# A change to a kernel

A Trainium2 kernel in Tile for eight cores. Each change is traced through the code before it is run; then its result is given, and at the end why.

## The inputs

From the reference program:

~~~python
kernel_name = 'mk_adj_preln_d1_adj_r2_7eca2c'
_drawn_inputs = setup_float32
def setup_float32(seed: int=0):
    np.random.seed(seed)
    _w = jnp.asarray
    def _rec_inputs():
        import jax
        import jax.numpy as jnp
        _gk = jax.random.key(0)
        x = -0.0002928 + 1 * jax.random.normal(jax.random.fold_in(_gk, 1), (8, 1024, 256), jnp.float32)
        _a = jax.random.bernoulli(jax.random.fold_in(_gk, 2), 0.00390625, (1024, 1024))
        _af = _a.astype(jnp.float32)
        adj = _af
        return (x, adj)
    x, adj = _rec_inputs()
    def _L0_gnn_setup():
        import jax, jax.numpy as jnp
        import numpy as np
        B, N, D, H = (4, 1024, 256, 8)
        HD = D // H
        key = jax.random.key(0)
        ks = jax.random.split(key, 10)
        x = jax.random.normal(ks[0], (B, N, D), dtype=jnp.float32)
        adj = (jax.random.uniform(ks[1], (N, N)) < 0.1).astype(jnp.float32)
        s = 1.0 / np.sqrt(D)
        Wq = jax.random.normal(ks[2], (D, D), dtype=jnp.float32) * s
        Wk = jax.random.normal(ks[3], (D, D), dtype=jnp.float32) * s
        Wv = jax.random.normal(ks[4], (D, D), dtype=jnp.float32) * s
        Wo = jax.random.normal(ks[5], (D, D), dtype=jnp.float32) * s
        bq = jnp.zeros((D,), jnp.float32)
        bk = jnp.zeros((D,), jnp.float32)
        bv = jnp.zeros((D,), jnp.float32)
        bo = jnp.zeros((D,), jnp.float32)
        return {'x': x, 'adj': adj, 'Wq': Wq, 'bq': bq, 'Wk': Wk, 'bk': bk, 'Wv': Wv, 'bv': bv, 'Wo': Wo, 'bo': bo}
    _L0_gnn_all = _L0_gnn_setup()
    _L0_gnn_in = {k: v for k, v in _L0_gnn_all.items() if k in ('Wq', 'bq', 'Wk', 'bk', 'Wv', 'bv', 'Wo', 'bo')}
    del _L0_gnn_all
    return {'x': x, 'adj': adj, 'L0_gnn_Wq': _L0_gnn_in['Wq'], 'L0_gnn_bq': _L0_gnn_in['bq'], 'L0_gnn_Wk': _L0_gnn_in['Wk'], 'L0_gnn_bk': _L0_gnn_in['bk'], 'L0_gnn_Wv': _L0_gnn_in['Wv'], 'L0_gnn_bv': _L0_gnn_in['bv'], 'L0_gnn_Wo': _L0_gnn_in['Wo'], 'L0_gnn_bo': _L0_gnn_in['bo']}
def setup_float32(seed=0):
    import zlib
    import numpy as np
    out = dict(_drawn_inputs(seed))
    spreads = {'L0_gnn_bq': (0.0, 0.664),
     'L0_gnn_bk': (0.0, 0.8),
     'L0_gnn_bv': (0.0, 0.1),
     'L0_gnn_bo': (0.0, 0.1)}
    factors = {}
    for name, (base, spread) in spreads.items():
        noise = np.random.default_rng([zlib.crc32(name.encode()), seed]).standard_normal(out[name].shape)
        drawn = base * np.exp(spread * noise) if base else spread * noise
        out[name] = jnp.asarray(drawn.astype(out[name].dtype))
    for name, factor in factors.items():
        out[name] = (out[name] * factor).astype(out[name].dtype)
    return out
def setup_inputs():
    return {k: jnp.asarray(v).astype(jnp.bfloat16) for k, v in setup_float32(0).items()}
~~~

## The kernel

This version passes the check below. Parts that the changes do not touch are left out, as marked.

~~~python
import math
import concourse.bass as bass
import concourse.tile as tile
from concourse import mybir
BF = mybir.dt.bfloat16
F32 = mybir.dt.float32
ACT = mybir.ActivationFunctionType
ALU = mybir.AluOpType
AX = mybir.AxisListType
N, D, H, HD = 1024, 256, 8, 32
NT = 8
EPS = 1e-5
SCALE = 1.0 / math.sqrt(HD)
CHUNKS = [(0, 2), (2, 2), (4, 2), (6, 1), (7, 1)]
VW = HD + 1
GROUPS = [(0,), (1,), (2,), (3,), (4,)]
EBUFS = 8
HORD = (0, 2, 1, 3)
ATS = [(0, 2), (2, 8)]
FLAG = 1
UZ = 18
QUIET = 24000
BIAS = 1500
SPLIT = 4
COLD = 5500
T0 = 6600
SAFE = 30.0
def input_shard_spec():
    cores = ("core_a", "core_b", "hbm")
    return {"x": (cores, None, None), "adj": (None, cores)}
def kernel(tc, ins, outs):
    nc = tc.nc
    out = outs[0]
    with tc.sbuf_pool(name="const", bufs=1) as cp:
        oki, kept = fast(tc, ins, out, cp)
        ok = nc.values_load(oki[:], min_val=0, max_val=1)
        with tc.If(ok == 0):
            fallback(tc, out, *kept)
class Task:
    def __init__(self, eng, dur, prio, fn, deps, ring=None, frees=None, fixed=None, flex=False, after=0, late=False):
        self.eng, self.dur, self.prio, self.fn, self.deps = eng, dur, prio, fn, deps
        self.ring, self.frees, self.fixed, self.flex, self.after = ring, frees, fixed, flex, after
        self.late = late
        self.end = None
def plan():
    steps = []
    for ci, (t0, nt) in enumerate(CHUNKS):
        kts = range(0, NT, 4 // nt)
        if ci == 0:
            steps += [(ci, t0, nt, hg, kt0) for kt0 in kts for hg in range(2)]
        else:
            steps += [(ci, t0, nt, hg, kt0) for hg in range(2) for kt0 in kts]
    ufirst = [2 * next(k for k, s in enumerate(steps) if s[0] == c) for c in range(len(CHUNKS))]
    return ufirst, 2 * len(steps), steps, None
def order(tasks):
    free = {"pe": 400, "act": 2300, "dve": 2200, "pool": 6800, "dma": 0, "sp": 8000}
    rings, ring_end, frees_left = [], {}, {}
    for t in tasks:
        if t.frees is not None:
            frees_left[t.frees] = frees_left.get(t.frees, 0) + 1
    todo, out, last_pe = list(tasks), [], 400
    def ready(t, eng):
        r = t.fixed if t.fixed is not None else 0
        for d in t.deps:
            if d.end is None:
                return None
            same = d.eng == eng
            r = max(r, d.end + (0 if d.eng == "dma" or eng == "act" == d.eng else 60 if same else 220 if d.eng == "pe" else 160) + t.after)
        if t.ring is not None and t.ring not in rings and len(rings) >= 2:
            old = rings[-2]
            if frees_left[old]:
                return None
            r = max(r, ring_end[old] + 160)
        return r
    while todo:
        best = None
        for t in todo:
            opts = [(t.eng, t.dur if not isinstance(t.dur, tuple) else t.dur[0])]
            if isinstance(t.eng, tuple):
                opts = list(zip(t.eng, t.dur))
            cand = None
            for eng, dur in opts:
                r = ready(t, eng)
                if r is None:
                    break
                s = max(r, free[eng])
                wait = s + dur + (BIAS if eng == "dve" and len(opts) > 1 else 0)
                if cand is None or wait < cand[3]:
                    cand = (s, eng, dur, wait)
            if cand and (best is None or (cand[0], t.prio) < (best[0], best[3].prio)):
                best = (*cand[:3], t)
        s, eng, dur, t = best
        if eng == "pe":
            n = int((s - free["pe"] - 100) // (210 if free["pe"] < COLD or t.late else 110))
            if n > 0:
                out.append((free["pe"], "gap", min(n, 40 if s < QUIET else 2)))
        t.eng = eng
        t.end = s + dur
        if eng != "dma":
            free[eng] = t.end
        if t.ring is not None and t.ring not in rings:
            rings.append(t.ring)
        if t.frees is not None:
            frees_left[t.frees] -= 1
            ring_end[t.frees] = max(ring_end.get(t.frees, 0), t.end)
        out.append((s, "task", t))
        todo.remove(t)
    out.sort(key=lambda e: e[0])
    return [(k, t) for _, k, t in out]
def fast(tc, ins, out, cp):
# ... lines 111 to 122 left out
    ):
        xs = cp.tile([128, NT, D], BF, name="xs")
        xv = x[0].rearrange("(t p) d -> p t d", p=128)
        W = {}
        for nm in ("Wq", "Wk", "Wv", "Wo"):
            W[nm] = cp.tile([128, 2, D], BF, name=nm)
        def loadw(eng, nm):
            eng.dma_start(out=W[nm][:], in_=ins["L0_gnn_" + nm].rearrange("(c p) e -> p c e", p=128))
        adjs = cp.tile([128, NT, 128], BF, name="adjs")
        av_ = adj.rearrange("(t p) k -> p t k", p=128)
        bqk = cp.tile([128, 3, 2], BF, name="bqk")
        bo = cp.tile([128, D], BF, name="bo")
        def loadb(eng, j, nm):
            eng.dma_start(out=bqk[:, j, :], in_=ins["L0_gnn_" + nm].rearrange("(c p) -> p c", p=128))
# ... lines 137 to 151 left out
        ident = cp.tile([128, 128], BF, name="ident")
        onesf = cp.tile([128, 128], BF, name="onesf")
        onesn = cp.tile([128, 128], BF, name="onesn")
# ... lines 155 to 159 left out
        KZ = cp.tile([128, 4, N], BF, name="KZ")
        zeros = cp.tile([128, 256], BF, name="zeros")
        nc.vector.memset(zeros[:], 0.0)
        nc.vector.memset(KZ[:, 0:2], 0.0)
        epst = cp.tile([128, 1], F32, name="epst")
        nc.gpsimd.memset(epst[:], EPS)
        expo = cp.tile([128, 4], F32, name="expo")
        nc.gpsimd.memset(expo[:], -0.5)
        bqk32 = cp.tile([128, 3, 2], F32, name="bqk32")
        V = cp.tile([128, NT, H, VW], BF, name="V")
        nc.gpsimd.memset(V[:, :, :, HD : HD + 1], 1.0)
        nc.gpsimd.memset(onesn[:], 1.0 / N)
        hsum = cp.tile([128, 2, 32], BF, name="hsum")
# ... lines 173 to 177 left out
        hT = cp.tile([128, 2, N], BF, name="hT")
        QT = cp.tile([128, 2, N], BF, name="QT")
        KT = cp.tile([128, 2, N], BF, name="KT")
        st = cp.tile([128, NT, 6], F32, name="st")
        mv = cp.tile([128, NT, 2], F32, name="mv")
        rstd = cp.tile([128, NT], F32, name="rstd")
        hn = cp.tile([128, NT, D], BF, name="hn")
        atm = [cp.tile([128, (b - a) * 128], BF, name=f"atm{a}") for a, b in ATS]
        ats = [cp.tile([128, NT, (b - a) * 128], BF, name=f"at{a}") for a, b in ATS]
        opened = {}
        lone = cp.tile([128, NT], F32, name="lone")
        diag = cp.tile([128, NT, 128], BF, name="diag")
        Vm = cp.tile([128, H * VW], BF, name="Vm")
        spare = [psA.tile([128, 512], F32, name="acc0")]
        tasks = []
        V_, S_, G_, T_ = "dve", "act", "pool", "pe"
        def add(eng, dur, prio, fn, deps=(), **kw):
            t = Task(eng, dur, prio, fn, [d for d in deps if d is not None], **kw)
            tasks.append(t)
            return t
        def due(u):
            return T0 + 920 * u
        def got(ns):
            return add("dma", 0, 0, None, fixed=ns)
        def busy(n):
            for _ in range(n):
                first = not begun
                begun.add(0)
                nc.tensor.matmul(
                    spare[0][:, 272:512], lhsT=zeros[:, 0:128], rhs=zeros[:, 0:240],
                    start=first, stop=False, skip_group_check=True,
                )
        begun = set()
        tens = {}
# ... lines 212 to 216 left out
        def bias32():
            nc.scalar.copy(bqk32[:, 0:2], bqk[:, 0:2])
        t_bias = add(S_, 100, due(0) - 1200, bias32, [b_in])
        t_stats, t_rstd, t_norm, t_h = {}, {}, {}, {}
        for p in range(4):
            base = due(4 * p) - 9500
            def stats(t):
                nc.vector.bn_stats(st[:, t, :], xs[:, t, :])
            def aggr(t):
                nc.vector.bn_aggr(mv[:, t, :], st[:, t, :])
            def rstd_(p):
                sl = slice(2 * p, 2 * p + 2)
                nc.scalar.activation(rstd[:, sl], mv[:, sl, 1], ACT.Ln, bias=epst[:])
                nc.scalar.activation(rstd[:, sl], rstd[:, sl], ACT.Exp, scale=-0.5)
            def rstd_pool(p):
                sl = slice(2 * p, 2 * p + 2)
                nc.gpsimd.tensor_scalar(rstd[:, sl], mv[:, sl, 1], EPS, None, ALU.add)
                nc.gpsimd.tensor_tensor(rstd[:, sl], rstd[:, sl], expo[:, 0:2], ALU.pow)
            def norm(t):
                nc.vector.tensor_scalar(
                    hn[:, t, :], xs[:, t, :], mv[:, t, 0:1], rstd[:, t : t + 1], ALU.subtract, ALU.mult
                )
            def flip(p, t):
                if t == 2 * p:
                    tens["pt", p] = psX.tile([128, 2, 256], BF, name="pt", tag="x")
                for kc in range(2):
                    nc.tensor.transpose(
                        tens["pt", p][:, kc, (t % 2) * 128 : (t % 2) * 128 + 128],
                        hn[:, t, kc * 128 : kc * 128 + 128], ident[:],
                    )
            def relu(p):
                nc.vector.tensor_scalar_max(hT[:, :, p * 256 : p * 256 + 256], tens.pop(("pt", p))[:], 0.0)
# ... lines 249 to 263 left out
        def proj_mm(key, p, nm, hg):
            if key not in tens:
                tens[key] = psX.tile([128, 2, 256], F32, name="ps_p", tag="x")
            for kc in range(2):
                nc.tensor.matmul(
                    tens[key][:, (nm, hg) != key[2], :], lhsT=W[nm][:, kc, hg * 128 : hg * 128 + 128],
                    rhs=hT[:, kc, p * 256 : p * 256 + 256], start=kc == 0, stop=kc == 1,
                )
        def proj_out(key, p, nm, hg, eng):
            dst, b = (QT, 0) if nm == "Wq" else (KT, 1)
            src = tens[key][:, (nm, hg) != key[2], :]
            cs = slice(p * 256, p * 256 + 256)
            if eng == V_:
                nc.vector.tensor_scalar_add(dst[:, hg, cs], src, bqk32[:, b, hg : hg + 1])
            else:
                nc.scalar.activation(dst[:, hg, cs], src, ACT.Identity, bias=bqk32[:, b, hg : hg + 1])
        def proj_both(key, p, nm):
            dst, b = (QT, 0) if nm == "Wq" else (KT, 1)
            nc.vector.tensor_tensor(
                dst[:, :, p * 256 : p * 256 + 256], tens[key][:],
                bqk32[:, b].unsqueeze(2).to_broadcast([128, 2, 256]), ALU.add,
            )
        def project(p, what, need, engs):
            key = ("proj", p, what[0])
            mms = [
# ... lines 289 to 304 left out
        ufirst, U, steps, hold = plan()
        for ci, p in ((1, 1), (2, 2), (3, 3)):
            project(p, (("Wq", 0), ("Wq", 1)), (due(ufirst[ci]) - 10000, due(ufirst[ci]) - 10000), None)
        def spread(hg, i):
            r = slice(32 * i, 32 * i + 32)
            nc.sync.dma_start(out=KZ[r, hg * 2 + i % 2, :], in_=KT[r, hg, :])
        t_z = {}
        for hg in range(2):
# ... lines 313 to 315 left out
        def projv_mm(p, j):
            if j == 0:
                tens["v", p] = psX.tile([128, 2, D], F32, name="ps_v", tag="x")
            t = 2 * p + j
            for kc in range(2):
                nc.tensor.matmul(
                    tens["v", p][:, j, :], lhsT=hT[:, kc, t * 128 : t * 128 + 128], rhs=W["Wv"][:, kc, :],
                    start=kc == 0, stop=kc == 1,
                )
        def projv_out(p):
            o = V[:, 2 * p : 2 * p + 2, :, 0:HD].rearrange("p t h d -> p (t h) d")
            nc.vector.tensor_copy(o, tens.pop(("v", p))[:].rearrange("p t (h d) -> p (t h) d", d=HD))
        for p in range(4):
            mm = [
                add(T_, 230, due(4 * p + 6), lambda p=p, j=j: projv_mm(p, j), [t_h[p], wv_in], ring=("v", p))
                for j in range(2)
            ]
            t_v[p] = add(V_, 600, due(4 * p + 7), lambda p=p: projv_out(p), mm, frees=("v", p))
        t_at, t_diag = {}, {}
        def adj_mm(j):
            t0, t1 = ATS[j]
            tens["at", j] = pa = psX.tile([128, t1 - t0, 128], BF, name="pa", tag="x")
            for t in range(t0, t1):
                nc.tensor.transpose(pa[:, t - t0, :], adjs[:, t, :], ident[:])
        def adj_out(j):
            nc.vector.tensor_copy(atm[j][:], tens.pop(("at", j))[:].rearrange("p t q -> p (t q)"))
        def adj_enter(j):
            block = tc.collective(
                replica_groups=[list(range(8))], shared_outs=[ats[j][:]], sems=1, stream=f"adj{j}"
            )
            opened["adj", j] = block, block.__enter__()
        def adj_share(j):
            block, cc = opened.pop(("adj", j))
            inc = cc.remote_dma_broadcast_einops(
                ats[j][:], atm[j][:], remote_sem=cc.sems[0], repeat="R p f -> S p R f"
            )
            cc.wait_inc(cc.sems[0], inc, acquire=[ats[j][:]])
            block.__exit__(None, None, None)
        def at_ap(k0, k1, t0, t1):
            j = int(t0 >= ATS[1][0])
            return ats[j][:, k0:k1, (t0 - ATS[j][0]) * 128 : (t1 - ATS[j][0]) * 128]
        def degree_mm(t0, nt):
            tens["deg", t0] = ps = psX.tile([128, nt], F32, name="ps_deg", tag="x")
            for j in range(nt):
                for kt in range(NT):
                    nc.tensor.matmul(
                        ps[:, j : j + 1], lhsT=at_ap(kt, kt + 1, t0 + j, t0 + j + 1)[:, 0, :], rhs=onesf[:, 0:1],
                        start=kt == 0, stop=kt == NT - 1,
                    )
        def degree_out(t0, nt):
            nc.vector.tensor_single_scalar(lone[:, t0 : t0 + nt], tens.pop(("deg", t0))[:], 0.0, ALU.is_equal)
        def degree_diag(t):
            nc.gpsimd.tensor_tensor(
                diag[:, t, :], ident[:], lone[:, t : t + 1].to_broadcast([128, 128]), ALU.mult
            )
        t_send = None
        for j, (t0, t1) in enumerate(ATS):
            en = add(G_, 300, -9000 + j, lambda j=j: adj_enter(j), [t_send])
            mm = add(T_, 70 * (t1 - t0), due(7 * j) - 4000, lambda j=j: adj_mm(j), [adj_in[j], ident_in], ring=("at", j))
            o = add(V_, 66 + 67 * (t1 - t0), due(7 * j) - 4000, lambda j=j: adj_out(j), [mm], frees=("at", j))
            t_send = add(G_, 300, due(7 * j) - 4000, lambda j=j: adj_share(j), [o, en])
            there = add("dma", 2900 if j == 0 else 6000, 0, None, [t_send])
            for t in range(t0, t1):
                t_at[t] = there
        for ci, (t0, nt) in enumerate(CHUNKS):
            need = due(ufirst[ci] + 9) if ci < 2 else due(ufirst[ci] - 5)
            mm = add(T_, 260 * nt, need, lambda t0=t0, nt=nt: degree_mm(t0, nt),
                     [t_at[t0]], ring=("deg", t0))
            o = add(V_, 75, need, lambda t0=t0, nt=nt: degree_out(t0, nt), [mm], frees=("deg", t0))
            for t in range(t0, t0 + nt):
                t_diag[t] = add(G_, 400, need, lambda t=t: degree_diag(t), [o])
        def mean_mm(part):
            if part == 0:
                tens["mean"] = psX.tile([128, H * VW], F32, name="ps_m", tag="x")
            for t in range(2 * part, 2 * part + 2):
                nc.tensor.matmul(
                    tens["mean"][:], lhsT=onesn[:], rhs=V[:, t].rearrange("p h d -> p (h d)"),
                    start=t == 0, stop=t == NT - 1,
                )
        mm = [
            add(T_, 240, due(18), lambda part=part: mean_mm(part), [t_v[p] for p in range(4)], ring="mean")
            for part in range(4)
        ]
        t_mean = add(V_, 340, due(19), lambda: nc.vector.tensor_copy(Vm[:], tens.pop("mean")[:]), mm, frees="mean")
        cb = cp.tile([128, D], F32, name="cb")
        bvb = cp.tile([128, 2, 128], BF, name="bvb")
        bo_in = got(8200)
        def bvb_():
            for c in range(2):
                nc.vector.tensor_scalar_mul(bvb[:, c, :], onesf[:], bqk32[:, 2, c : c + 1])
        def cb_mm():
            tens["cb"] = psX.tile([128, D], F32, name="psc", tag="x")
            for c in range(2):
                nc.tensor.matmul(tens["cb"][:], lhsT=bvb[:, c, :], rhs=W["Wo"][:, c, :], start=c == 0, stop=c == 1)
        t1 = add(G_, 130, due(20), lambda: nc.gpsimd.tensor_copy(bqk32[:, 2], bqk[:, 2]), [bo_in])
        t1 = add(V_, 300, due(21), bvb_, [t1])
        t1 = add(T_, 230, due(21), cb_mm, [t1, wo_in], ring="cb")
        t_cb = add(V_, 335, due(22), lambda: nc.vector.tensor_tensor(cb[:], tens.pop("cb")[:], bo[:], ALU.add), [t1],
                   frees="cb")
        sqr = cp.tile([128, 2, 2, N], BF, name="sqr")
        nrm = cp.tile([128, 1], BF, name="nrm")
        nrow = cp.tile([1, 2, 32], F32, name="nrow")
        bnd = cp.tile([1, 32], F32, name="bnd")
        okm = cp.tile([1, 1], F32, name="okm")
        okall = cp.tile([1, 8], F32, name="okall")
        okf = cp.tile([1, 1], F32, name="okf")
        oki = cp.tile([1, 1], mybir.dt.int32, name="oki")
        def guard_sq(i, hg, half):
            src = (QT, KT)[i]
            sl = slice(half * 512, half * 512 + 512)
            nc.gpsimd.tensor_tensor(sqr[:, i, hg, sl], src[:, hg, sl], src[:, hg, sl], ALU.mult)
        def guard_mm(j):
            i, half = divmod(j, 2)
            if j == 0:
                tens["g"] = psX.tile([128, 512], F32, name="ps_g", tag="x")
            for hg in range(2):
                nc.tensor.matmul(
                    tens["g"][32 * j : 32 * j + 32, :], lhsT=hsum[:, hg, :],
                    rhs=sqr[:, i, hg, half * 512 : half * 512 + 512], start=hg == 0, stop=hg == 1,
                    tile_position=(0, 32 * j), skip_group_check=True,
                )
        def guard_max():
            nc.vector.reduce_max(nrm[:], tens.pop("g")[:], axis=AX.X)
        def guard_row():
            tens["gb"] = ps = psX.tile([1, 128], F32, name="ps_b", tag="x")
            nc.tensor.matmul(ps[:], lhsT=nrm[:], rhs=ident[:], start=True, stop=True)
        def guard_bound():
            row = tens.pop("gb")[:].rearrange("o (i f h) -> o i h f", i=2, f=2)
            nc.vector.reduce_max(nrow[:], row, axis=AX.X)
            nc.vector.tensor_tensor(bnd[:], nrow[:, 0], nrow[:, 1], ALU.mult)
            nc.vector.reduce_max(okm[:], bnd[:], axis=AX.X)
        def guard_flag():
            nc.vector.tensor_single_scalar(okall[:], okall[:], (SAFE / SCALE) ** 2, ALU.is_le)
            nc.vector.tensor_reduce(okf[:], okall[:], axis=AX.X, op=ALU.min)
            nc.vector.tensor_copy(oki[:], okf[:])
        gm = []
        for i in (1, 0):
            for half in range(2):
                src = t_k if i == 1 else t_q
                gm += [
                    add(G_, 1107, due(26 if i == 1 else 36), lambda i=i, hg=hg, half=half: guard_sq(i, hg, half),
                        [src[p, hg] for p in (2 * half, 2 * half + 1)])
                    for hg in range(2)
                ]
        mm = [add(T_, 450, due(42), lambda j=j: guard_mm(j), gm, ring="g") for j in range(4)]
        t1 = add(V_, 600, due(42), guard_max, mm, frees="g")
        t1 = add(T_, 60, due(42), guard_row, [t1], ring="gb")
        t_ok = add(V_, 240, due(42), guard_bound, [t1], frees="gb")
        accs, Es = {(0, 0): spare[0]}, {}
        fresh = {(0, 0)}
        def scores(u):
            k, hp = divmod(u, 2)
            ci, t0, nt, hg, kt0 = steps[k]
            ktn, nq = 4 // nt, nt * 128
            qs = slice(t0 * 128, t0 * 128 + nq)
            tens["S", u] = S = psS.tile([128, 2, ktn, nq], F32, name="S", tag="s")
            for kj in range(ktn):
                for j in range(2):
                    kt = kt0 + kj
                    ks = slice(kt * 128, kt * 128 + 128)
                    if u >= UZ:
                        r, w, lhsT = 64 * j, 64, KZ[64 * j : 64 * j + 64, hg * 2 + hp, ks]
                    else:
                        r = 32 * HORD[hp * 2 + j]
                        w, lhsT = 32, KT[r : r + 32, hg, ks]
                    nc.tensor.matmul(
                        S[:, j, kj, :], lhsT=lhsT, rhs=QT[r : r + w, hg, qs], start=True, stop=True,
                        tile_position=(r, 0),
                    )
        def expo_(u):
            k, hp = divmod(u, 2)
            ci, t0, nt, hg, kt0 = steps[k]
            if hp == 0:
                Es[k] = ep.tile([128, 4, 4 // nt, nt * 128], BF, name="E")
            nc.scalar.activation(Es[k][:, 2 * hp : 2 * hp + 2], tens.pop(("S", u))[:], ACT.Exp, scale=SCALE)
        def masked(u, a, b, eng):
            k = u // 2
            ci, t0, nt, hg, kt0 = steps[k]
            ktn, nq = 4 // nt, nt * 128
            E = Es[k]
            am = at_ap(kt0, kt0 + ktn, t0, t0 + nt)
            if eng == G_:
                nc.gpsimd.tensor_tensor(E[:, a], E[:, a], am, ALU.mult)
            else:
                nc.vector.tensor_tensor(
                    E[:, a:b], E[:, a:b], am.unsqueeze(1).to_broadcast([128, b - a, ktn, nq]), ALU.mult
                )
        def attend(u):
            k, hp = divmod(u, 2)
            ci, t0, nt, hg, kt0 = steps[k]
            new = (ci, hg) not in accs
            if (ci, hg) in fresh:
                fresh.remove((ci, hg))
                new = True
            elif new:
                accs[ci, hg] = psA.tile([128, 512], F32, name=f"acc{hg}")
            acc = spare[0] = accs[ci, hg]
            for i in (2 * hp + 1, 2 * hp):
                for kj in range(4 // nt):
                    for q in range(nt):
                        o = q * 4 * VW + HORD[i] * VW
                        nc.tensor.matmul(
                            acc[:, o : o + VW], lhsT=Es[k][:, i, kj, q * 128 : q * 128 + 128],
                            rhs=V[:, kt0 + kj, hg * 4 + HORD[i], :], start=new, stop=False, skip_group_check=True,
                        )
                        new = False
        t_exp, t_att, t_fill = {}, {}, {}
        t_on = {}
        for u in range(U):
            k, hp = divmod(u, 2)
            ci, t0, nt, hg, kt0 = steps[k]
            kps = sorted({(kt0 + j) // 2 for j in range(4 // nt)})
            qps = sorted({(t0 + j) // 2 for j in range(nt)})
            deps = [t_k[p, hg] for p in kps] if u < UZ else [t_z[hg, HORD[2 * hp]], t_z[hg, HORD[2 * hp + 1]]]
            deps += [t_q[p, hg] for p in qps]
            if u >= 2:
                deps.append(t_exp[u - 2])
            t_fill[u] = add(T_, 390, due(u) - 9000, lambda u=u: scores(u), deps)
            deps = [t_fill[u]] + ([t_exp[u - 1]] if u else [])
            if hp == 0 and k >= EBUFS:
                deps += [t_att[2 * (k - EBUFS)], t_att[2 * (k - EBUFS) + 1]]
            t_exp[u] = add(S_, 904, due(u), lambda u=u: expo_(u), deps)
            amd = [t_at[t0]]
            late = 2500 if u < U - 8 else -4000 if u < U - 4 else -16000
            if hp == 0:
                ms = [
                    add((V_, G_) if u < U - 6 else V_, (335, 1107), due(u + 1) + late,
                        lambda e=V_, u=u: masked(u, 0, 1, e), [t_exp[u]] + amd, flex=True),
                    add(V_, 335, due(u + 1) + late, lambda u=u: masked(u, 1, 2, V_), [t_exp[u]] + amd),
                ]
            elif u % SPLIT == 1 and u < U - 6:
                ms = [
                    add((V_, G_), (335, 1107), due(u + 1) + late,
                        lambda e=V_, u=u: masked(u, 2, 3, e), [t_exp[u]] + amd, flex=True),
                    add(V_, 335, due(u + 1) + late, lambda u=u: masked(u, 3, 4, V_), [t_exp[u]] + amd),
                ]
            else:
                ms = [add(V_, 602, due(u + 1) + late, lambda u=u: masked(u, 2, 4, V_), [t_exp[u]] + amd)]
            vs = [t_v[p] for p in kps]
            t_att[u] = add(T_, 200, due(u + 2) + late + abs(late), lambda u=u: attend(u), ms + vs, late=u >= U - 3)
            t_att[u].acc = (ci, hg)
        def f1_mm(ci, hg):
            t0, nt = CHUNKS[ci]
            for q in range(nt):
                nc.tensor.matmul(
                    accs[ci, hg][:, q * 4 * VW : (q + 1) * 4 * VW], lhsT=diag[:, t0 + q, :],
                    rhs=Vm[:, hg * 4 * VW : (hg + 1) * 4 * VW], start=False, stop=True, skip_group_check=True,
                )
        def a4(ci, hg):
            nt = CHUNKS[ci][1]
            return accs[ci, hg][:, 0 : nt * 4 * VW].rearrange("p (q h d) -> p q h d", q=nt, d=VW)
        def f1_rec(ci, hg):
            rec = tens["rec", ci, hg] = wp.tile([128, CHUNKS[ci][1], 4], F32, name="rec")
            nc.vector.reciprocal(rec[:], a4(ci, hg)[:, :, :, HD])
        def f1_on(ci, hg):
            nt = CHUNKS[ci][1]
            on = tens["on", ci, hg] = wp.tile([128, nt, 4, HD], BF, name=f"on{hg}")
            nc.vector.tensor_tensor(
                on[:], a4(ci, hg)[:, :, :, 0:HD],
                tens.pop(("rec", ci, hg))[:].unsqueeze(3).to_broadcast([128, nt, 4, HD]), ALU.mult,
            )
        def f2_mm(ci, hg):
            nt = CHUNKS[ci][1]
            on = tens.pop(("on", ci, hg))
            pt = tens["ptO", ci, hg] = psX.tile([128, nt * 128], BF, name="ptO", tag="x")
            for q in range(nt):
                nc.tensor.transpose(
                    pt[:, q * 128 : q * 128 + 128], on[:, q].rearrange("p h d -> p (h d)"), ident[:]
                )
        def f2_out(ci, hg):
            oT = tens["oT", ci, hg] = wp.tile([128, CHUNKS[ci][1] * 128], BF, name=f"oT{hg}")
            nc.vector.tensor_copy(oT[:], tens.pop(("ptO", ci, hg))[:])
        group_of = {ci: g for g, cs in enumerate(GROUPS) for ci in cs}
        mines = {}
        def f3_mm(ci, q):
            tens["po", ci, q] = po = psX.tile([128, D], F32, name="po", tag="x")
            for hg in range(2):
                nc.tensor.matmul(
                    po[:], lhsT=tens["oT", ci, hg][:, q * 128 : q * 128 + 128], rhs=W["Wo"][:, hg, :],
                    start=hg == 0, stop=False,
                )
            nc.tensor.matmul(po[:], lhsT=ident[:], rhs=xs[:, CHUNKS[ci][0] + q, :], start=False, stop=True)
        def f3_out(ci, q):
            t = CHUNKS[ci][0] + q
            g = group_of[ci]
            g0 = CHUNKS[GROUPS[g][0]][0]
            nc.vector.tensor_tensor(mines[g][:, t - g0, :], tens.pop(("po", ci, q))[:], cb[:], ALU.add)
        def enter(g):
            every = cp.tile([128, 8, mines[g].shape[1], D], BF, name=f"every{g}")
            flag = [okall[:]] if g == FLAG else []
            block = tc.collective(replica_groups=[list(range(8))], shared_outs=[every[:]] + flag, sems=1, stream=g)
            opened[g] = block, block.__enter__(), every, flag
        def share(g):
            g0 = CHUNKS[GROUPS[g][0]][0]
            block, cc, every, flag = opened.pop(g)
            inc = cc.remote_dma_broadcast_einops(
                every[:], mines[g][:], remote_sem=cc.sems[0], repeat="R p t d -> S p R t d"
            )
            if flag:
                inc += cc.remote_dma_broadcast_einops(
                    okall[:], okm[:], remote_sem=cc.sems[0], repeat="R p f -> S p (R f)"
                )
            cc.wait_inc(cc.sems[0], inc, acquire=[every[:]] + flag)
            block.__exit__(None, None, None)
            gn = mines[g].shape[1]
            ov = out.rearrange("r (t p) d -> p r t d", p=128)
            for t in range(gn):
                nc.sync.dma_start(out=ov[:, :, g0 + t, :], in_=every[:, :, t, :])
        ready = {}
        before = None
        for ci, (t0, nt) in enumerate(CHUNKS):
            g = group_of[ci]
            if g not in mines:
                mines[g] = cp.tile([128, sum(CHUNKS[c][1] for c in GROUPS[g]), D], BF, name=f"mine{g}")
            last = ufirst[ci] + 16 // (2 // nt) - 1
            need = due(last + 4) - 12000
            t_o = []
            for hg in range(2):
                mine_att = [t for t in t_att.values() if t.acc == (ci, hg)]
                m = add(T_, 60 * nt + 50, need, lambda ci=ci, hg=hg: f1_mm(ci, hg),
                        mine_att + [t_mean] + [t_diag[t] for t in range(t0, t0 + nt)], late=ci == len(CHUNKS) - 1)
                r = add(V_, 110 * nt, need, lambda ci=ci, hg=hg: f1_rec(ci, hg), [m])
                on = add(V_, 170 * nt, need, lambda ci=ci, hg=hg: f1_on(ci, hg), [r])
                t_on[ci, hg] = on
                f = add(T_, 60 * nt + 50, need, lambda ci=ci, hg=hg: f2_mm(ci, hg), [on, ident_in], ring=("ptO", ci, hg),
                        late=ci == len(CHUNKS) - 1)
                t_o.append(add(V_, 70 + 130 * nt, need, lambda ci=ci, hg=hg: f2_out(ci, hg), [f],
                               frees=("ptO", ci, hg)))
            outs_ = []
            for q in range(nt):
                m = add(T_, 340, need, lambda ci=ci, q=q: f3_mm(ci, q), t_o + [wo_in], ring=("po", ci, q),
                        late=ci == len(CHUNKS) - 1)
                outs_.append(add(V_, 335, need, lambda ci=ci, q=q: f3_out(ci, q), [m, t_cb],
                                 frees=("po", ci, q)))
            ready.setdefault(g, []).extend(outs_)
            if ci == GROUPS[g][-1]:
                en = add(G_, 400, need - 5000, lambda g=g: enter(g), [t_att[last - 4], before])
                sh = add(G_, 600, need, lambda g=g: share(g), [en] + ready[g] + ([t_ok] if g == FLAG else []),
                         after=(3000, 3000, 1500, 800, 0)[g])
                before = sh
                if g == FLAG:
                    add(V_, 230, due(U - 6), guard_flag, [sh], after=9000)
        for t in t_att.values():
            ci, hg = t.acc
            if ci and (ci - 1, hg) in t_on:
                t.deps.append(t_on[ci - 1, hg])
        gap_at = 0
        busy(1)
        for kind, t in order(tasks):
            if kind == "gap":
                busy(t)
            elif t.fn:
                if t.flex:
                    t.fn(t.eng)
                else:
                    t.fn()
    return oki, (ats, QT, KT, V, xs, cb, W["Wo"], ident)
def fallback(tc, out, ats, QT, KT, V, xs, cb, Wo, ident):
    nc = tc.nc
# ... lines 675 to 679 left out
    ):
        mine = fp.tile([128, NT, D], BF, name="fmine")
        AT = fp.tile([128, NT, N], BF, name="AT")
        for a, (t0, t1) in zip(ats, ATS):
            nc.vector.tensor_copy(AT[:, :, t0 * 128 : t1 * 128], a[:])
        with tc.For_i(0, NT) as t:
            pm = fX.tile([128, NT, 128], BF, name="fpt")
            for kt in range(NT):
                nc.tensor.transpose(pm[:, kt, :], AT[:, kt, bass.ds(t * 128, 128)], ident[:])
            madd = fw.tile([128, NT, 128], F32, name="madd")
            nc.vector.tensor_scalar(madd[:], pm[:], 1.0, 1e9, ALU.subtract, ALU.mult)
            on = fw.tile([128, D], BF, name="fon")
            Qt = fw.tile([128, 2, 128], BF, name="fQ")
            nc.vector.tensor_copy(Qt[:], QT[:, :, bass.ds(t * 128, 128)])
            for h in range(H):
                r = 32 * (h % 4)
                S = fS.tile([128, N], F32, name="fS")
# ... lines 697 to 702 left out
                sm = fw.tile([128, N], F32, name="fsm")
# ... lines 704 to 706 left out
                mx = fw.tile([128, 1], F32, name="fmx")
                nc.vector.reduce_max(mx[:], sm[:], axis=AX.X)
                nc.vector.tensor_scalar_mul(mx[:], mx[:], -1.0)
                P = fw.tile([128, N], BF, name="fP")
                den = fw.tile([128, 1], F32, name="fden")
                nc.scalar.activation(P[:], sm[:], ACT.Exp, bias=mx[:], accum_out=den[:])
                nc.vector.reciprocal(den[:], den[:])
                pt = fX.tile([128, NT, 128], BF, name="fpt")
                for kt in range(NT):
                    nc.tensor.transpose(pt[:, kt, :], P[:, kt * 128 : kt * 128 + 128], ident[:])
                PT = fw.tile([128, NT, 128], BF, name="fPT")
                nc.vector.tensor_copy(PT[:], pt[:])
                o = fX.tile([128, HD], F32, name="fo")
# ... lines 720 to 724 left out
            po = fX.tile([128, 2, 128], BF, name="fpo")
            for hg in range(2):
                nc.tensor.transpose(po[:, hg, :], on[:, hg * 128 : hg * 128 + 128], ident[:])
            oT = fw.tile([128, 2, 128], BF, name="foT")
            nc.vector.tensor_copy(oT[:], po[:])
            pr = fX.tile([128, D], F32, name="fpr")
            for hg in range(2):
                nc.tensor.matmul(pr[:], lhsT=oT[:, hg, :], rhs=Wo[:, hg, :], start=hg == 0, stop=hg == 1)
            res = fw.tile([128, D], F32, name="fres")
# ... lines 734 to 738 left out
        every = fp.tile([128, 8, NT, D], BF, name="fevery")
        with tc.collective(replica_groups=[list(range(8))], shared_outs=[every[:]], sems=1) as cc:
            inc = cc.remote_dma_broadcast_einops(
                every[:], mine[:], remote_sem=cc.sems[0], repeat="R p t d -> S p R t d"
            )
            cc.wait_inc(cc.sems[0], inc, acquire=[every[:]])
        ov = out.rearrange("r (t p) d -> p r t d", p=128)
        for t in range(NT):
            nc.sync.dma_start(out=ov[:, :, t, :], in_=every[:, :, t, :])
~~~

## The check

Each version is built for the chip and then run in the instruction-level simulator with its race detector on. The run must end, and the outputs must be finite and agree with the reference within bounds. A version can fail by a data race, a semaphore race, a deadlock, NaN or inf, wrong values, a read of memory that it has not written, or a refusal by the build. The simulator fills memory that was never written with NaN and refuses most reads of bytes that still belong to an earlier tile. Tile gives a tile its slot at its first write; tiles of one tag take their slots in the order in which the code first writes them, while other ready work may be reordered; a deadlock over slots is found when the kernel is built.

## Change 1, to the kernel above

~~~diff
--- before.py
+++ after.py
@@ -11,9 +11,8 @@
 NT = 8
 EPS = 1e-5
 SCALE = 1.0 / math.sqrt(HD)
-CHUNKS = [(0, 2), (2, 2), (4, 2), (6, 1), (7, 1)]
+CHUNKS = [(0, 256), (256, 256), (512, 256), (768, 128), (896, 64), (960, 64)]
 VW = HD + 1
-GROUPS = [(0,), (1,), (2,), (3,), (4,)]
 EBUFS = 8
 HORD = (0, 2, 1, 3)
 ATS = [(0, 2), (2, 8)]
@@ -36,6 +35,9 @@
         ok = nc.values_load(oki[:], min_val=0, max_val=1)
         with tc.If(ok == 0):
             fallback(tc, out, *kept)
+def blocks(ci):
+    r0, nq = CHUNKS[ci]
+    return [(r // 128, r % 128, min(nq, 128)) for r in range(r0, r0 + nq, 128)]
 class Task:
     def __init__(self, eng, dur, prio, fn, deps, ring=None, frees=None, fixed=None, flex=False, after=0, late=False):
         self.eng, self.dur, self.prio, self.fn, self.deps = eng, dur, prio, fn, deps
@@ -44,12 +46,12 @@
         self.end = None
 def plan():
     steps = []
-    for ci, (t0, nt) in enumerate(CHUNKS):
-        kts = range(0, NT, 4 // nt)
+    for ci, (r0, nq) in enumerate(CHUNKS):
+        kts = range(0, NT, 512 // nq)
         if ci == 0:
-            steps += [(ci, t0, nt, hg, kt0) for kt0 in kts for hg in range(2)]
+            steps += [(ci, r0, nq, hg, kt0) for kt0 in kts for hg in range(2)]
         else:
-            steps += [(ci, t0, nt, hg, kt0) for hg in range(2) for kt0 in kts]
+            steps += [(ci, r0, nq, hg, kt0) for hg in range(2) for kt0 in kts]
     ufirst = [2 * next(k for k, s in enumerate(steps) if s[0] == c) for c in range(len(CHUNKS))]
     return ufirst, 2 * len(steps), steps, None
 def order(tasks):
@@ -351,15 +353,15 @@
             )
             cc.wait_inc(cc.sems[0], inc, acquire=[ats[j][:]])
             block.__exit__(None, None, None)
-        def at_ap(k0, k1, t0, t1):
-            j = int(t0 >= ATS[1][0])
-            return ats[j][:, k0:k1, (t0 - ATS[j][0]) * 128 : (t1 - ATS[j][0]) * 128]
+        def at_ap(k0, k1, r0, r1):
+            j = int(r0 >= ATS[1][0] * 128)
+            return ats[j][:, k0:k1, r0 - ATS[j][0] * 128 : r1 - ATS[j][0] * 128]
         def degree_mm(t0, nt):
             tens["deg", t0] = ps = psX.tile([128, nt], F32, name="ps_deg", tag="x")
             for j in range(nt):
                 for kt in range(NT):
                     nc.tensor.matmul(
-                        ps[:, j : j + 1], lhsT=at_ap(kt, kt + 1, t0 + j, t0 + j + 1)[:, 0, :], rhs=onesf[:, 0:1],
+                        ps[:, j : j + 1], lhsT=at_ap(kt, kt + 1, (t0 + j) * 128, (t0 + j + 1) * 128)[:, 0, :], rhs=onesf[:, 0:1],
                         start=kt == 0, stop=kt == NT - 1,
                     )
         def degree_out(t0, nt):
@@ -377,7 +379,7 @@
             there = add("dma", 2900 if j == 0 else 6000, 0, None, [t_send])
             for t in range(t0, t1):
                 t_at[t] = there
-        for ci, (t0, nt) in enumerate(CHUNKS):
+        for ci, (t0, nt) in enumerate([(0, 2), (2, 2), (4, 2), (6, 1), (7, 1)]):
             need = due(ufirst[ci] + 9) if ci < 2 else due(ufirst[ci] - 5)
             mm = add(T_, 260 * nt, need, lambda t0=t0, nt=nt: degree_mm(t0, nt),
                      [t_at[t0]], ring=("deg", t0))
@@ -465,9 +467,9 @@
         fresh = {(0, 0)}
         def scores(u):
             k, hp = divmod(u, 2)
-            ci, t0, nt, hg, kt0 = steps[k]
-            ktn, nq = 4 // nt, nt * 128
-            qs = slice(t0 * 128, t0 * 128 + nq)
+            ci, r0, nq, hg, kt0 = steps[k]
+            ktn = 512 // nq
+            qs = slice(r0, r0 + nq)
             tens["S", u] = S = psS.tile([128, 2, ktn, nq], F32, name="S", tag="s")
             for kj in range(ktn):
                 for j in range(2):
@@ -484,16 +486,16 @@
                     )
         def expo_(u):
             k, hp = divmod(u, 2)
-            ci, t0, nt, hg, kt0 = steps[k]
+            ci, r0, nq, hg, kt0 = steps[k]
             if hp == 0:
-                Es[k] = ep.tile([128, 4, 4 // nt, nt * 128], BF, name="E")
+                Es[k] = ep.tile([128, 4, 512 // nq, nq], BF, name="E")
             nc.scalar.activation(Es[k][:, 2 * hp : 2 * hp + 2], tens.pop(("S", u))[:], ACT.Exp, scale=SCALE)
         def masked(u, a, b, eng):
             k = u // 2
-            ci, t0, nt, hg, kt0 = steps[k]
-            ktn, nq = 4 // nt, nt * 128
+            ci, r0, nq, hg, kt0 = steps[k]
+            ktn = 512 // nq
             E = Es[k]
-            am = at_ap(kt0, kt0 + ktn, t0, t0 + nt)
+            am = at_ap(kt0, kt0 + ktn, r0, r0 + nq)
             if eng == G_:
                 nc.gpsimd.tensor_tensor(E[:, a], E[:, a], am, ALU.mult)
             else:
@@ -502,7 +504,7 @@
                 )
         def attend(u):
             k, hp = divmod(u, 2)
-            ci, t0, nt, hg, kt0 = steps[k]
+            ci, r0, nq, hg, kt0 = steps[k]
             new = (ci, hg) not in accs
             if (ci, hg) in fresh:
                 fresh.remove((ci, hg))
@@ -511,11 +513,11 @@
                 accs[ci, hg] = psA.tile([128, 512], F32, name=f"acc{hg}")
             acc = spare[0] = accs[ci, hg]
             for i in (2 * hp + 1, 2 * hp):
-                for kj in range(4 // nt):
-                    for q in range(nt):
+                for kj in range(512 // nq):
+                    for q, (_, _, n) in enumerate(blocks(ci)):
                         o = q * 4 * VW + HORD[i] * VW
                         nc.tensor.matmul(
-                            acc[:, o : o + VW], lhsT=Es[k][:, i, kj, q * 128 : q * 128 + 128],
+                            acc[0:n, o : o + VW], lhsT=Es[k][:, i, kj, q * 128 : q * 128 + n],
                             rhs=V[:, kt0 + kj, hg * 4 + HORD[i], :], start=new, stop=False, skip_group_check=True,
                         )
                         new = False
@@ -523,9 +525,9 @@
         t_on = {}
         for u in range(U):
             k, hp = divmod(u, 2)
-            ci, t0, nt, hg, kt0 = steps[k]
-            kps = sorted({(kt0 + j) // 2 for j in range(4 // nt)})
-            qps = sorted({(t0 + j) // 2 for j in range(nt)})
+            ci, r0, nq, hg, kt0 = steps[k]
+            kps = sorted({(kt0 + j) // 2 for j in range(512 // nq)})
+            qps = [r0 // 256]
             deps = [t_k[p, hg] for p in kps] if u < UZ else [t_z[hg, HORD[2 * hp]], t_z[hg, HORD[2 * hp + 1]]]
             deps += [t_q[p, hg] for p in qps]
             if u >= 2:
@@ -535,7 +537,7 @@
             if hp == 0 and k >= EBUFS:
                 deps += [t_att[2 * (k - EBUFS)], t_att[2 * (k - EBUFS) + 1]]
             t_exp[u] = add(S_, 904, due(u), lambda u=u: expo_(u), deps)
-            amd = [t_at[t0]]
+            amd = [t_at[r0 // 128]]
             late = 2500 if u < U - 8 else -4000 if u < U - 4 else -16000
             if hp == 0:
                 ms = [
@@ -552,61 +554,60 @@
             else:
                 ms = [add(V_, 602, due(u + 1) + late, lambda u=u: masked(u, 2, 4, V_), [t_exp[u]] + amd)]
             vs = [t_v[p] for p in kps]
-            t_att[u] = add(T_, 200, due(u + 2) + late + abs(late), lambda u=u: attend(u), ms + vs, late=u >= U - 3)
+            t_att[u] = add(T_, 200 if nq > 64 else 400, due(u + 2) + late + abs(late), lambda u=u: attend(u), ms + vs, late=u >= U - 3)
             t_att[u].acc = (ci, hg)
         def f1_mm(ci, hg):
-            t0, nt = CHUNKS[ci]
-            for q in range(nt):
+            for q, (t, off, n) in enumerate(blocks(ci)):
                 nc.tensor.matmul(
-                    accs[ci, hg][:, q * 4 * VW : (q + 1) * 4 * VW], lhsT=diag[:, t0 + q, :],
+                    accs[ci, hg][0:n, q * 4 * VW : (q + 1) * 4 * VW], lhsT=diag[:, t, off : off + n],
                     rhs=Vm[:, hg * 4 * VW : (hg + 1) * 4 * VW], start=False, stop=True, skip_group_check=True,
                 )
         def a4(ci, hg):
-            nt = CHUNKS[ci][1]
-            return accs[ci, hg][:, 0 : nt * 4 * VW].rearrange("p (q h d) -> p q h d", q=nt, d=VW)
+            bs = blocks(ci)
+            return accs[ci, hg][0 : bs[0][2], 0 : len(bs) * 4 * VW].rearrange("p (q h d) -> p q h d", q=len(bs), d=VW)
         def f1_rec(ci, hg):
-            rec = tens["rec", ci, hg] = wp.tile([128, CHUNKS[ci][1], 4], F32, name="rec")
-            nc.vector.reciprocal(rec[:], a4(ci, hg)[:, :, :, HD])
+            bs = blocks(ci)
+            rec = tens["rec", ci, hg] = wp.tile([128, len(bs), 4], F32, name="rec")
+            nc.vector.reciprocal(rec[0 : bs[0][2]], a4(ci, hg)[:, :, :, HD])
         def f1_on(ci, hg):
-            nt = CHUNKS[ci][1]
-            on = tens["on", ci, hg] = wp.tile([128, nt, 4, HD], BF, name=f"on{hg}")
+            bs = blocks(ci)
+            n = bs[0][2]
+            on = tens["on", ci, hg] = wp.tile([128, len(bs), 4, HD], BF, name=f"on{hg}")
             nc.vector.tensor_tensor(
-                on[:], a4(ci, hg)[:, :, :, 0:HD],
-                tens.pop(("rec", ci, hg))[:].unsqueeze(3).to_broadcast([128, nt, 4, HD]), ALU.mult,
+                on[0:n], a4(ci, hg)[:, :, :, 0:HD],
+                tens.pop(("rec", ci, hg))[0:n].unsqueeze(3).to_broadcast([n, len(bs), 4, HD]), ALU.mult,
             )
         def f2_mm(ci, hg):
-            nt = CHUNKS[ci][1]
             on = tens.pop(("on", ci, hg))
-            pt = tens["ptO", ci, hg] = psX.tile([128, nt * 128], BF, name="ptO", tag="x")
-            for q in range(nt):
+            pt = tens["ptO", ci, hg] = psX.tile([128, CHUNKS[ci][1]], BF, name="ptO", tag="x")
+            for q, (_, _, n) in enumerate(blocks(ci)):
                 nc.tensor.transpose(
-                    pt[:, q * 128 : q * 128 + 128], on[:, q].rearrange("p h d -> p (h d)"), ident[:]
+                    pt[:, q * 128 : q * 128 + n], on[0:n, q].rearrange("p h d -> p (h d)"), ident[0:n, 0:n]
                 )
         def f2_out(ci, hg):
-            oT = tens["oT", ci, hg] = wp.tile([128, CHUNKS[ci][1] * 128], BF, name=f"oT{hg}")
+            oT = tens["oT", ci, hg] = wp.tile([128, CHUNKS[ci][1]], BF, name=f"oT{hg}")
             nc.vector.tensor_copy(oT[:], tens.pop(("ptO", ci, hg))[:])
-        group_of = {ci: g for g, cs in enumerate(GROUPS) for ci in cs}
         mines = {}
         def f3_mm(ci, q):
+            t, off, n = blocks(ci)[q]
             tens["po", ci, q] = po = psX.tile([128, D], F32, name="po", tag="x")
             for hg in range(2):
                 nc.tensor.matmul(
-                    po[:], lhsT=tens["oT", ci, hg][:, q * 128 : q * 128 + 128], rhs=W["Wo"][:, hg, :],
+                    po[0:n], lhsT=tens["oT", ci, hg][:, q * 128 : q * 128 + n], rhs=W["Wo"][:, hg, :],
                     start=hg == 0, stop=False,
                 )
-            nc.tensor.matmul(po[:], lhsT=ident[:], rhs=xs[:, CHUNKS[ci][0] + q, :], start=False, stop=True)
+            nc.tensor.matmul(po[0:n], lhsT=ident[:, off : off + n], rhs=xs[:, t, :], start=False, stop=True)
         def f3_out(ci, q):
-            t = CHUNKS[ci][0] + q
-            g = group_of[ci]
-            g0 = CHUNKS[GROUPS[g][0]][0]
-            nc.vector.tensor_tensor(mines[g][:, t - g0, :], tens.pop(("po", ci, q))[:], cb[:], ALU.add)
+            n = blocks(ci)[q][2]
+            nc.vector.tensor_tensor(
+                mines[ci][:, q, :], tens.pop(("po", ci, q))[0:n], cb[0:n], ALU.add
+            )
         def enter(g):
-            every = cp.tile([128, 8, mines[g].shape[1], D], BF, name=f"every{g}")
+            every = cp.tile([blocks(g)[0][2], 8, len(blocks(g)), D], BF, name=f"every{g}")
             flag = [okall[:]] if g == FLAG else []
             block = tc.collective(replica_groups=[list(range(8))], shared_outs=[every[:]] + flag, sems=1, stream=g)
             opened[g] = block, block.__enter__(), every, flag
         def share(g):
-            g0 = CHUNKS[GROUPS[g][0]][0]
             block, cc, every, flag = opened.pop(g)
             inc = cc.remote_dma_broadcast_einops(
                 every[:], mines[g][:], remote_sem=cc.sems[0], repeat="R p t d -> S p R t d"
@@ -617,23 +618,22 @@
                 )
             cc.wait_inc(cc.sems[0], inc, acquire=[every[:]] + flag)
             block.__exit__(None, None, None)
-            gn = mines[g].shape[1]
             ov = out.rearrange("r (t p) d -> p r t d", p=128)
-            for t in range(gn):
-                nc.sync.dma_start(out=ov[:, :, g0 + t, :], in_=every[:, :, t, :])
+            for q, (t, off, n) in enumerate(blocks(g)):
+                nc.sync.dma_start(out=ov[off : off + n, :, t, :], in_=every[:, :, q, :])
         ready = {}
         before = None
-        for ci, (t0, nt) in enumerate(CHUNKS):
-            g = group_of[ci]
-            if g not in mines:
-                mines[g] = cp.tile([128, sum(CHUNKS[c][1] for c in GROUPS[g]), D], BF, name=f"mine{g}")
-            last = ufirst[ci] + 16 // (2 // nt) - 1
+        for ci, (r0, nq) in enumerate(CHUNKS):
+            g = ci
+            nt = len(blocks(ci))
+            mines[g] = cp.tile([blocks(ci)[0][2], nt, D], BF, name=f"mine{g}")
+            last = ufirst[ci] + nq // 16 - 1
             need = due(last + 4) - 12000
             t_o = []
             for hg in range(2):
                 mine_att = [t for t in t_att.values() if t.acc == (ci, hg)]
                 m = add(T_, 60 * nt + 50, need, lambda ci=ci, hg=hg: f1_mm(ci, hg),
-                        mine_att + [t_mean] + [t_diag[t] for t in range(t0, t0 + nt)], late=ci == len(CHUNKS) - 1)
+                        mine_att + [t_mean] + [t_diag[b[0]] for b in blocks(ci)], late=ci == len(CHUNKS) - 1)
                 r = add(V_, 110 * nt, need, lambda ci=ci, hg=hg: f1_rec(ci, hg), [m])
                 on = add(V_, 170 * nt, need, lambda ci=ci, hg=hg: f1_on(ci, hg), [r])
                 t_on[ci, hg] = on
@@ -648,13 +648,12 @@
                 outs_.append(add(V_, 335, need, lambda ci=ci, q=q: f3_out(ci, q), [m, t_cb],
                                  frees=("po", ci, q)))
             ready.setdefault(g, []).extend(outs_)
-            if ci == GROUPS[g][-1]:
-                en = add(G_, 400, need - 5000, lambda g=g: enter(g), [t_att[last - 4], before])
-                sh = add(G_, 600, need, lambda g=g: share(g), [en] + ready[g] + ([t_ok] if g == FLAG else []),
-                         after=(3000, 3000, 1500, 800, 0)[g])
-                before = sh
-                if g == FLAG:
-                    add(V_, 230, due(U - 6), guard_flag, [sh], after=9000)
+            en = add(G_, 400, need - 5000, lambda g=g: enter(g), [t_att[last - 4], before])
+            sh = add(G_, 600, need, lambda g=g: share(g), [en] + ready[g] + ([t_ok] if g == FLAG else []),
+                     after=(3000, 3000, 1500, 800, 800, 0)[g])
+            before = sh
+            if g == FLAG:
+                add(V_, 230, due(U - 6), guard_flag, [sh], after=9000)
         for t in t_att.values():
             ci, hg = t.acc
             if ci and (ci - 1, hg) in t_on:
~~~

### Trace

1. The hunks in order.
   - `CHUNKS` now holds rows: 256, 256, 256, 128, 64, 64. `GROUPS` is gone and the group is `ci`.
   - `blocks(ci)` gives (tile, offset, rows).
   - `plan` steps key tiles by `512 // nq`.
   - `at_ap` takes rows, and the degree loop keeps the old tile list.
   - `scores`, `expo_` and `masked` use `nq`; the shapes of S and E change.
   - `attend` and `f1_mm` write `acc[0:n]`; `a4`, `f1_rec` and `f1_on` read `0:n`.
   - `f2_mm`, `f2_out`, `f3_mm` and `f3_out` handle 64-row blocks.
   - `every` and `mine` become 64-partition tiles for groups 4 and 5; the stores take `off : off + n`.
   - The `after` tuple has six entries.

2. Step counts. Chunks 0 to 2 have 4 key groups by 2 head groups, so 8 steps each and u = 0..47. Chunk 3 has 2 by 2 steps, u = 48..55. For 64 rows `range(0, 8, 8)` gives one key group, so chunk 4 is u = 56..59 and chunk 5 is u = 60..63. U stays 64. `last = ufirst + nq // 16 - 1` gives 15, 31, 47, 55, 59, 63, each the true last unit. `t_att[last - 4]` is 59 for chunk 5, which exists. The degree list has five entries against six in `ufirst`, so its index is in range and all eight `t_diag` entries are made.

3. Do the reads of hT products match? `qps = [r0 // 256]` gives 0, 1, 2, 3, 3, 3, the projection blocks that hold those rows. `kps` for 64 rows is {0, 1, 2, 3}. The dependency lists therefore still name the right producers.

4. Mask addresses. For r0 = 960, `at_ap(0, 8, 960, 1024)` takes j = 1 and columns 704:768 of a 768-column tile. The mask is [128, 8, 64], and `E[:, a]` is also [128, 8, 64]. The degree call with t0 + j = 7 takes 640:768. All are inside and correctly placed.

5. Score banks. S is [128, 2, 8, 64] in F32, so each j is 512 floats, one 2 KiB bank. The two row tiles at r = 0 and r = 64 write different banks, which is what the Trainium skill's PSUM page demands of row tiles. Each kj starts its own group with `start=True, stop=True` and never accumulates later, so cleared bits of its neighbours lose nothing.

6. Values of a half block. `f1_mm` uses `diag[:, t, off : off + n]`, so output row m takes the flag of row off + m. The residual uses `ident[:, off : off + n]` against all of `xs[:, t, :]`, which selects row off + m. `f2_mm` transposes [64, 128] with a 64x64 identity into `pt` [128, 64]. `f2_out` copies exactly that. `rec` and `on` rows above 64 are unwritten and unread. `f3_out` writes all 64 rows of `mines[ci]`. The result is right.

7. Sharing. `every4` is [64, 8, 1, 256] and its einops string keeps the rank. Stores go to `ov[0:64, :, 7, :]` and `ov[64:128, :, 7, :]`, which are disjoint. The wait uses the sum of the increments returned, and `before` chains the six groups on the pool queue. Growth is about 4.5 KiB of SBUF; pool sizes are left out, so no total is formed.

8. The accumulator bank. Other writers of `acc` besides `attend` and `f1_mm` exist: `busy` writes `spare[0][:, 272:512]` with `lhsT=zeros[:, 0:128]`, which is all 128 partitions, and `start=first`, which is true only for the very first call. `attend` sets `spare[0] = accs[ci, hg]`. Does a half-height accumulator still leave `busy` writing clean bytes?

9. In chunks 0 to 3 the first matmul has M = 128 and `start=new`. The PSUM page says a first matmul clears the bits of its whole bank over the quadrants it writes, here all four. The next `busy` finds clear bits at 272:512 in every quadrant and overwrites; later ones add to this tile's own zeros. No older bytes are read.

10. In chunk 4, `acc[0:64, ...]` with `start=True` clears quadrants 0 and 1 only. Quadrants 2 and 3 keep the bits that earlier work in that bank left. The `psA` opening line is left out. S takes two banks a tile, and the planner keeps at most two rings live, so one slot each for `acc0` and `acc1` beside them is likely. Then the acc0 tile of (4, 0) sits on the bank of (3, 0), and (5, 0) on that of (4, 0).

11. Were those bits set? While (3, 0) is the spare, `busy` calls write all partitions at 272:512 and set them. Per unit the PE has roughly 390 + 200 ns of work against a 904 ns exponential, so `n = int((s - free["pe"] - 100) // ...)` is positive for many gaps, with `min(n, 2)` after QUIET. If no gap fell in chunk 3, a `busy` in (4, hg) overwrites and sets bits that chunk 5's half-height start cannot clear.

12. Does `busy` run on the half accumulators? After the last `attend`, the PE waits on `f1_rec`, `f1_on` and `f2_out` between `f1_mm`, `f2_mm` and `f3_mm`. Those waits exceed a few hundred ns, so gaps are emitted with `spare[0]` being a 64-row accumulator. That matmul has `start=False`: on partitions 64..127, columns 272:512, with bits set, it adds, and so reads bytes which the new tile never wrote and which belong to the previous `acc` tile.

13. Does this harm the answer? The old bytes there are zeros from earlier `busy` calls, and `a4` stops at row 64 and column 132. So the values would be right on silicon. The check, however, refuses most reads of bytes that still belong to an earlier tile, and an adding matmul is such a read under PSUM's written bits.

14. Remaining places. A new accumulator waits on `t_on[ci - 1, hg]`, which still covers chunks 4 and 5, so slot release order holds. Vector and scalar operands start at partition 0. No new bank sharing between engines appears.

15. Weighing. Indexing, shapes and values close. The one fault is the full-height filler matmul on an accumulator whose bits were cleared only for 64 partitions. The forecast is a refused stale read in PSUM in chunk 4 or 5. The doubt is the unseen slot count and whether an accumulating read is charged; if neither bites, the version passes.

Verdict before the run: it reads memory that it has not written, or goes out of bounds (chance of passing: 33 in 100).

### Result

The version read memory that it had not written, or went out of bounds.

~~~text
concourse.bass_interp.WorkerFailure: Worker process crashed during simulation: 1 (exit code 1), 2 (exit code 1), 3 (exit code 1), 4 (exit code 1), 5 (exit code 1), 6 (exit code 1), 7 (exit code 1), 8 (exit code 1)
Worker 1 raised RuntimeError: Attempt to read data for psum tensor acc1_1913 (id: 121) accessed memory that's potentially conflicting with
- acc1_1553 (line 513, id: 104)
(The other workers' errors are in this exception's `raised`, and on stderr.)
~~~

## Trying a fix

Step 12 found it. The refused read is the adding filler matmul of `busy`, over all partitions of `acc1_1913`, an accumulator of head group 1 and likely 64 rows high; `acc1_1553` is the earlier tile, allocated at line 513. The filler must cover only the rows that `attend` started.

~~~diff
--- before.py
+++ after.py
@@ -191,5 +191,5 @@
         diag = cp.tile([128, NT, 128], BF, name="diag")
         Vm = cp.tile([128, H * VW], BF, name="Vm")
-        spare = [psA.tile([128, 512], F32, name="acc0")]
+        spare = [psA.tile([128, 512], F32, name="acc0"), 128]
         tasks = []
         V_, S_, G_, T_ = "dve", "act", "pool", "pe"
@@ -207,5 +207,5 @@
                 begun.add(0)
                 nc.tensor.matmul(
-                    spare[0][:, 272:512], lhsT=zeros[:, 0:128], rhs=zeros[:, 0:240],
+                    spare[0][0 : spare[1], 272:512], lhsT=zeros[:, 0 : spare[1]], rhs=zeros[:, 0:240],
                     start=first, stop=False, skip_group_check=True,
                 )
@@ -513,4 +513,5 @@
                 accs[ci, hg] = psA.tile([128, 512], F32, name=f"acc{hg}")
             acc = spare[0] = accs[ci, hg]
+            spare[1] = blocks(ci)[0][2]
             for i in (2 * hp + 1, 2 * hp):
                 for kj in range(512 // nq):
~~~

`spare[1]` is 128 for chunks 0 to 3 and 64 for chunks 4 and 5, so each filler stays in the quadrants whose bits the first matmul of `attend` cleared. It overwrites there first and then adds to its own zeros. No tile, byte or dependency between engines is added. The risk left is a second fault in the 64-partition `mine`, `every` or store paths, which the early stop may have hidden; their shapes and rows match by count. Chance of passing: 86 in 100.

The patched version passed the check.

The run confirms that fillers no taller than their accumulator pass, and no hidden fault in the 64-partition sharing or stores appeared; the patched version was not run on a chip. This cures the fault: the filler no longer touches rows that the tile did not start. It adds no order and keeps the whole change; fillers on 64-row accumulators only span fewer array columns. A full-height zero matmul with a start, before `attend` in those chunks, would be another place to mend.

## Why change 1 failed

The Trainium skill's PSUM page gives the rule: a first matmul clears the written-bits of its bank only over the quadrants that it writes, and a matmul without a start adds wherever a bit is still set. Before the change every accumulator's first matmul wrote all 128 partitions, so all four quadrants were clear when the filler came.

On a chip only the checker's rule is broken: the filler adds zero products in columns past 264, and `a4` reads at most columns 0:264 and, in these chunks, rows 0 to 63 (not run).

The trace in hindsight. The forecast of the trace was right. Steps 10 to 13 decided it, and they hold.

Recounted: `last` is 15, 31, 47, 55, 59, 63; the mask columns are 704:768 of 768; the SBUF growth is 4096 + 512 bytes a partition, 4.5 KiB.

Step 10 guessed the slot count, since the opening of `psA` is left out; the message shows an `acc1` tile over an earlier `acc1` tile, but not which chunks the pair belongs to. The result also settles step 15's doubt: an accumulating matmul is charged as a read. Step 11's filler timing stays an estimate.

To carry over. When a PSUM accumulator is narrowed to fewer partitions, check every other matmul that adds into the same bank without a start: in each quadrant that it writes, the bits of its columns must be clear, or the tile must already have written the bytes that it adds to.
